# A change to a kernel

A Trainium2 kernel in Tile for eight cores. Each change is traced through the code before it is run; then its result is given, and at the end why.

## The inputs

From the reference program:

~~~python
kernel_name = 'mk_seq_preln_d1_jaxref_r4_1f2186'
~~~

The reference program's inputs, by name, type and shape, before any split over the cores:

~~~text
L0_attn_x: bfloat16 [1, 4096, 512]
L0_attn_A_log: bfloat16 [512, 16]
L0_attn_D: bfloat16 [512]
L0_attn_x_proj_w: bfloat16 [160, 512]
L0_attn_dt_proj_w: bfloat16 [512, 128]
L0_attn_dt_proj_b: bfloat16 [512]
L0_ffn_router_logits: bfloat16 [512, 8]
L0_ffn_gating_einsum: bfloat16 [8, 2, 512, 512]
L0_ffn_linear: bfloat16 [8, 512, 512]
L0_ffn_per_expert_scale: bfloat16 [8]
L0_ffn_router_scale: bfloat16 [512]
~~~

## The kernel

This version passes the check below. Lines that stand in the diff are not repeated here, as marked.

~~~python
import concourse.tile as tile
import concourse.bass as bass
from concourse import mybir
# ... lines 4 to 15 stand in the diff
        "L0_ffn_gating_einsum": (MESH, None, None, None),
    }
def kernel(tc, ins, outs):
    nc = tc.nc
# ... lines 20 to 300 stand in the diff
~~~

## The check

Each version is built for the chip and then run in the instruction-level simulator with its race detector on. The run must end, and the outputs must be finite and agree with the reference within bounds. A version can fail by a data race, a semaphore race, a deadlock, NaN or inf, wrong values, a read of memory that it has not written, or a refusal by the build. The simulator fills memory that was never written with NaN and refuses most reads of bytes that still belong to an earlier tile. Tile gives a tile its slot at its first write; tiles of one tag take their slots in the order in which the code first writes them, while other ready work may be reordered; a deadlock over slots is found when the kernel is built.

## Change 1, to the kernel above

~~~diff
--- before.py
+++ after.py
@@ -4,12 +4,15 @@
 from concourse.kernels.custom_comms.mesh import tile_mesh_allgather_device, tile_mesh_alltoall_device
 F32 = mybir.dt.float32
 BF = mybir.dt.bfloat16
-I32 = mybir.dt.int32
 OP = mybir.AluOpType
 AF = mybir.ActivationFunctionType
 AX = mybir.AxisListType
+ET = mybir.EngineType
 G = [list(range(8))]
 MESH = ("core_a", "core_b", "hbm")
+CH = [128, 128, 128, 128]
+NC = len(CH)
+BASE = [8 * sum(CH[:c]) for c in range(NC)]
 def input_shard_spec():
     return {
         "L0_attn_A_log": (MESH, None),
@@ -20,281 +23,442 @@
     x = ins["L0_attn_x"]
     out = outs[0]
     pid = nc.sync.partition_id()
-    with tc.sbuf_pool(name="w", bufs=1) as W, tc.sbuf_pool(name="per", bufs=1) as S:
-        pro_cm = tc.sbuf_pool(name="pro", bufs=1)
-        P = pro_cm.__enter__()
-        nhalf = S.tile([128, 1], F32, name="nhalf")
+    dld = [nc.dram_tensor(f"dld{c}", [64, 8, n], F32) for c, n in enumerate(CH)]
+    bcd = [nc.dram_tensor(f"bcd{c}", [32, 8, n], F32) for c, n in enumerate(CH)]
+    ogd = [nc.dram_tensor(f"ogd{c}", [n, 8, 512], BF) for c, n in enumerate(CH)]
+    with tc.sbuf_pool(name="w", bufs=1) as W, tc.sbuf_pool(name="sc", bufs=2) as A:
+        early_cm = tc.sbuf_pool(name="early", bufs=1)
+        E = early_cm.__enter__()
+        xb = W.tile([128, NC, 512], BF, name="xb")
+        wx = E.tile([128, 512], BF, name="wx")
+        wbc = E.tile([32, 512], BF, name="wbc")
+        wdt = E.tile([128, 4, 128], BF, name="wdt")
+        brow = W.tile([1, 8, 2, 64], BF, name="brow")
+        gl = E.tile([128, 8, 512], BF, name="gl")
+        dbc = W.tile([128, 512], BF, name="dbc")
+        alog = E.tile([8, 128], BF, name="alog")
+        rw = E.tile([128, 4, 8], BF, name="rw")
+        rs = E.tile([4, 128], BF, name="rs")
+        pes = W.tile([128, 8], BF, name="pes")
+        def ldx(c):
+            n = CH[c]
+            nc.sync.dma_start(out=xb[0:n, c, :], in_=x[0, bass.ds(pid * n + BASE[c], n), :])
+        nc.scalar.dma_start(out=wx[:], in_=ins["L0_attn_x_proj_w"][0:128, :])
+        nc.scalar.dma_start(out=wdt[:], in_=ins["L0_attn_dt_proj_w"].rearrange("(a p) r -> p a r", p=128))
+        ldx(0)
+        nc.sync.dma_start(out=wbc[:], in_=ins["L0_attn_x_proj_w"][128:160, :])
+        for k in range(2):
+            nc.sync.dma_start(out=brow[:, :, k, :], in_=ins["L0_attn_dt_proj_b"].rearrange("(o s d) -> o s d", o=1, s=8))
+        nc.sync.dma_start(out=gl[:], in_=ins["L0_ffn_gating_einsum"][0].rearrange("g (a p) f -> p (g a) f", p=128))
+        nc.sync.dma_start(out=alog[:], in_=ins["L0_attn_A_log"].rearrange("(j d) n -> j (d n)", j=8))
+        nc.sync.dma_start(out=dbc[:], in_=ins["L0_attn_D"][:].partition_broadcast(128))
+        for c in range(1, NC):
+            ldx(c)
+        nc.sync.dma_start(out=rw[:], in_=ins["L0_ffn_router_logits"].rearrange("(a p) e -> p a e", p=128))
+        nc.sync.dma_start(out=rs[:], in_=ins["L0_ffn_router_scale"].rearrange("(a p) -> a p", p=128))
+        nc.sync.dma_start(out=pes[:], in_=ins["L0_ffn_per_expert_scale"][:].partition_broadcast(128))
+        nhalf = W.tile([128, 1], F32, name="nhalf")
+        idb = W.tile([128, 128], BF, name="idb")
+        idf = W.tile([128, 128], F32, name="idf")
+        seld = W.tile([128, 8, 128], BF, name="seld")
+        idd = W.tile([128, 2, 128], BF, name="idd")
+        sel32 = W.tile([128, 4, 32], F32, name="sel32")
+        ones = W.tile([1, 128], BF, name="ones")
         nc.vector.memset(nhalf[:], -0.5)
-        def rsqrt(o, i, eps):
-            nc.vector.tensor_scalar(o, i, eps, None, OP.add)
-            nc.gpsimd.tensor_tensor(o, o, nhalf[:], OP.pow)
-        xb = P.tile([128, 4, 512], BF, name="xb")
-        for q in range(4):
-            nc.sync.dma_start(out=xb[:, q, :], in_=x[0, bass.ds(pid * 128 + q * 1024, 128), :])
-        wx = P.tile([128, 512], BF, name="wx")
-        wbc = P.tile([64, 512], BF, name="wbc")
-        wdt = P.tile([128, 4, 128], BF, name="wdt")
-        nc.scalar.dma_start(out=wx[:], in_=ins["L0_attn_x_proj_w"][0:128, :])
-        nc.scalar.dma_start(out=wbc[0:32, :], in_=ins["L0_attn_x_proj_w"][128:160, :])
-        nc.scalar.dma_start(out=wbc[32:64, :], in_=ins["L0_attn_x_proj_w"][128:160, :])
-        nc.scalar.dma_start(out=wdt[:], in_=ins["L0_attn_dt_proj_w"].rearrange("(a p) r -> p a r", p=128))
-        alog = P.tile([8, 128], BF, name="alog")
-        nc.scalar.dma_start(out=alog[:], in_=ins["L0_attn_A_log"].rearrange("(j d) n -> j (d n)", j=8))
-        bt = P.tile([8, 2, 64], BF, name="bt")
-        for k in range(2):
-            nc.scalar.dma_start(out=bt[:, k, :], in_=ins["L0_attn_dt_proj_b"].rearrange("(s d) -> s d", s=8))
-        gl = P.tile([128, 8, 512], BF, name="gl")
-        nc.sync.dma_start(out=gl[:], in_=ins["L0_ffn_gating_einsum"][0].rearrange("g (a p) f -> p (g a) f", p=128))
-        rw = P.tile([128, 4, 8], BF, name="rw")
-        nc.scalar.dma_start(out=rw[:], in_=ins["L0_ffn_router_logits"].rearrange("(a p) e -> p a e", p=128))
-        rs = P.tile([4, 128], BF, name="rs")
-        nc.scalar.dma_start(out=rs[:], in_=ins["L0_ffn_router_scale"].rearrange("(a p) -> a p", p=128))
-        dbc = P.tile([128, 512], BF, name="dbc")
-        nc.scalar.dma_start(out=dbc[:], in_=ins["L0_attn_D"][:].partition_broadcast(128))
-        pes = S.tile([128, 8], BF, name="pes")
-        nc.scalar.dma_start(out=pes[:], in_=ins["L0_ffn_per_expert_scale"][:].partition_broadcast(128))
-        lin = W.tile([128, 8, 4, 512], BF, name="lin")
-        for e in range(8):
-            nc.sync.dma_start(out=lin[:, e], in_=ins["L0_ffn_linear"][e].rearrange("(a p) f -> p a f", p=128))
-        idb = S.tile([128, 128], BF, name="idb")
-        idf = S.tile([128, 128], F32, name="idf")
-        seld = S.tile([128, 8, 128], BF, name="seld")
-        selb = S.tile([64, 2, 128], BF, name="selb")
-        idd = P.tile([128, 2, 128], BF, name="idd")
-        sel8 = S.tile([128, 8], F32, name="sel8")
-        if True:
-            C = P
-            it = C.tile([128, 128], F32, name="it")
-            t1 = C.tile([128, 1024], BF, name="t1")
-            kw = dict(allow_small_or_imprecise_dtypes=True)
-            nc.gpsimd.iota(it[:, 0:128], pattern=[[-1, 128]], base=0, channel_multiplier=1, **kw)
-            nc.vector.tensor_scalar(idf[:], it[:, 0:128], 0.0, None, OP.is_equal)
-            nc.vector.tensor_copy(idb[:], idf[:])
-            it2 = C.tile([128, 2, 2, 64], F32, name="it2")
-            nc.gpsimd.iota(it2[:], pattern=[[-64, 2], [0, 2], [-1, 64]], base=0, channel_multiplier=1, **kw)
-            nc.vector.tensor_scalar(idd[:], it2[:].rearrange("p a b c -> p a (b c)"), 0.0, None, OP.is_equal)
-            it3 = C.tile([128, 8, 8, 16], BF, name="it3")
+        nc.vector.memset(ones[:], 1.0)
+        kw = dict(allow_small_or_imprecise_dtypes=True)
+        it = E.tile([128, 128], F32, name="it")
+        nc.gpsimd.iota(it[:], pattern=[[-1, 128]], base=0, channel_multiplier=1, **kw)
+        nc.vector.tensor_scalar(idf[:], it[:], 0.0, None, OP.is_equal)
+        nc.vector.tensor_copy(idb[:], idf[:])
+        it2 = E.tile([128, 2, 2, 64], F32, name="it2")
+        nc.gpsimd.iota(it2[:], pattern=[[-64, 2], [0, 2], [-1, 64]], base=0, channel_multiplier=1, **kw)
+        nc.vector.tensor_scalar(idd[:], it2[:].rearrange("p a b c -> p a (b c)"), 0.0, None, OP.is_equal)
+        def consts():
+            t1 = E.tile([128, 1024], BF, name="t1")
+            it3 = E.tile([128, 8, 8, 16], BF, name="it3")
             nc.gpsimd.iota(it3[:], pattern=[[-8, 8], [-1, 8], [0, 16]], base=0, channel_multiplier=1, **kw)
             i3 = it3[:].rearrange("p a b c -> p (a b c)")
-            sd = seld[:].rearrange("p a b -> p (a b)")
             nc.vector.tensor_scalar(t1[:], i3, 0.0, None, OP.is_equal)
-            nc.vector.scalar_tensor_tensor(sd, i3, 64.0, t1[:], OP.is_equal, OP.add)
-            it4 = C.tile([64, 2, 8, 16], F32, name="it4")
-            nc.gpsimd.iota(it4[:], pattern=[[-16, 2], [0, 8], [-1, 16]], base=0, channel_multiplier=1, **kw)
-            i4 = it4[:].rearrange("p a b c -> p (a b c)")
-            nc.vector.tensor_scalar(t1[0:64, 0:256], i4, 0.0, None, OP.is_equal)
-            nc.vector.scalar_tensor_tensor(selb[:].rearrange("p a b -> p (a b)"), i4, 32.0, t1[0:64, 0:256], OP.is_equal, OP.add)
-            it5 = C.tile([128, 8], F32, name="it5")
-            nc.gpsimd.iota(it5[:], pattern=[[-16, 8]], base=0, channel_multiplier=1, **kw)
-            nc.vector.tensor_scalar(t1[:, 0:8], it5[:], 0.0, None, OP.is_ge)
-            nc.vector.scalar_tensor_tensor(sel8[:], it5[:], 15.0, t1[:, 0:8], OP.is_le, OP.mult)
-        wxT = P.tile([128, 4, 128], BF, name="wxT")
-        wbcT = P.tile([128, 4, 64], BF, name="wbcT")
-        wdtT = P.tile([128, 8, 2, 64], BF, name="wdtT")
-        asc = S.tile([128, 8], F32, name="asc")
-        bias = P.tile([128, 8], F32, name="bias")
-        rwf = S.tile([128, 4, 8], F32, name="rwf")
+            nc.vector.scalar_tensor_tensor(seld[:].rearrange("p a b -> p (a b)"), i3, 64.0, t1[:], OP.is_equal, OP.add)
+            it5 = E.tile([128, 4, 32], F32, name="it5")
+            t2 = E.tile([128, 128], F32, name="t2")
+            nc.gpsimd.iota(it5[:], pattern=[[128, 4], [-16, 32]], base=0, channel_multiplier=1, **kw)
+            i5 = it5[:].rearrange("p a b -> p (a b)")
+            nc.vector.tensor_scalar(t2[:], i5, 0.0, None, OP.is_ge)
+            nc.vector.scalar_tensor_tensor(sel32[:].rearrange("p a b -> p (a b)"), i5, 15.0, t2[:], OP.is_le, OP.mult)
+        wxT = W.tile([128, 4, 128], BF, name="wxT")
+        wbcT = W.tile([128, 4, 32], BF, name="wbcT")
+        wdtT = W.tile([128, 8, 2, 64], BF, name="wdtT")
+        asc = W.tile([128, 8], F32, name="asc")
+        rwf = W.tile([128, 4, 8], F32, name="rwf")
         wg = W.tile([128, 8, 4, 1024], BF, name="wg")
-        xd = S.tile([128, 4, 512], F32, name="xd")
-        recd = S.tile([128, 8, 512], BF, name="recd")
-        recu = S.tile([128, 8, 512], BF, name="recu")
-        recb = S.tile([64, 8, 512], BF, name="recb")
-        with tc.psum_pool(name="pps", bufs=1) as PP:
-            uh = P.tile([128, 4, 512], BF, name="uh")
-            ul = P.tile([128, 4, 512], BF, name="ul")
-            for q in range(4):
-                st = P.tile([128, 6], F32, name="st", bufs=4)
-                mv = P.tile([128, 2], F32, name="mv", bufs=4)
-                rstd = P.tile([128, 1], F32, name="rstd", bufs=4)
-                nc.vector.bn_stats(st[:], xb[:, q, :])
-                nc.vector.bn_aggr(mv[:], st[:])
-                rsqrt(rstd[:], mv[:, 1:2], 1e-5)
-                u = P.tile([128, 512], F32, name="u", bufs=2)
-                nc.vector.tensor_scalar(u[:], xb[:, q, :], mv[:, 0:1], rstd[:], OP.subtract, OP.mult)
-                nc.scalar.copy(uh[:, q, :], u[:])
-                nc.vector.tensor_sub(ul[:, q, :], u[:], uh[:, q, :])
-                nc.gpsimd.tensor_mul(xd[:, q, :], u[:], dbc[:])
-                nc.gpsimd.tensor_add(xd[:, q, :], xd[:, q, :], xb[:, q, :])
-            tp = PP.tile([128, 4, 128], BF, name="tp", bufs=2)
-            for a in range(4):
-                nc.tensor.transpose(tp[:, a, :], wx[:, a * 128:(a + 1) * 128], idb[:])
-            nc.scalar.copy(wxT[:], tp[:])
-            tp = PP.tile([128, 4, 128], BF, name="tp", bufs=2)
-            for a in range(4):
-                nc.tensor.transpose(tp[:, a, 0:64], wbc[:, a * 128:(a + 1) * 128], idb[0:64, 0:64])
-            nc.scalar.copy(wbcT[:], tp[:, :, 0:64])
-            tp = PP.tile([128, 4, 128], BF, name="tp", bufs=2)
-            for a in range(4):
-                nc.tensor.transpose(tp[:, a, :], wdt[:, a, :], idb[:])
-            for k in range(2):
-                nc.scalar.copy(wdtT[:, :, k, :], tp[:].rearrange("p a (s d) -> p (a s) d", s=2))
-            sm = PP.tile([128, 128], BF, name="sm")
-            nc.tensor.transpose(sm[:, 0:8], alog[:], idb[0:8, 0:8])
-            nc.tensor.transpose(sm[:, 16:24], bt[:].rearrange("p a b -> p (a b)"), idb[0:8, 0:8])
-            nc.tensor.transpose(sm[:, 32:36], rs[:], idb[0:4, 0:4])
-            nc.scalar.activation(asc[:], sm[:, 0:8], AF.Exp)
-            nc.vector.tensor_scalar(asc[:], asc[:], -1.0, None, OP.mult)
-            nc.vector.tensor_copy(bias[:], sm[:, 16:24])
-            rsT = P.tile([128, 4], F32, name="rsT")
-            nc.vector.tensor_scalar(rsT[:], sm[:, 32:36], float(512.0 ** -0.5), None, OP.mult)
-            for a in range(4):
-                nc.vector.tensor_scalar(rwf[:, a, :], rw[:, a, :], rsT[:, a:a + 1], None, OP.mult)
-            uT = P.tile([128, 4, 2, 512], BF, name="uT")
-            for a in range(4):
-                tpu = PP.tile([128, 2, 512], BF, name="tpu", bufs=2)
+        hlast = W.tile([128, 8], F32, name="hlast")
+        with tc.psum_pool(name="qps", bufs=1) as Q:
+            def bank(tag, shape, dt=F32):
+                return Q.tile(shape, dt, name=tag, bufs=2)
+            xds, recus, BCs = {}, {}, {}
+            def prologue(c):
+                n = CH[c]
+                st = A.tile([128, 6], F32, name="st")
+                mv = A.tile([128, 2], F32, name="mv")
+                rstd = A.tile([128, 1], F32, name="rstd")
+                xc = xb[0:n, c, :]
+                nc.vector.bn_stats(st[0:n], xc)
+                nc.vector.bn_aggr(mv[0:n], st[0:n])
+                nc.vector.tensor_scalar(rstd[0:n], mv[0:n, 1:2], 1e-5, None, OP.add)
+                nc.gpsimd.tensor_tensor(rstd[0:n], rstd[0:n], nhalf[0:n], OP.pow)
+                yield
+                u = A.tile([128, 512], F32, name="u", bufs=1)
+                uh = A.tile([128, 512], BF, name="uh", bufs=1)
+                ul = A.tile([128, 512], BF, name="ul", bufs=1)
+                nc.vector.tensor_scalar(u[0:n], xc, mv[0:n, 0:1], rstd[0:n], OP.subtract, OP.mult)
+                nc.scalar.copy(uh[0:n], u[0:n])
+                nc.vector.tensor_sub(ul[0:n], u[0:n], uh[0:n])
+                xd = A.tile([128, 512], F32, name="xd")
+                nc.gpsimd.tensor_mul(xd[0:n], u[0:n], dbc[0:n])
+                nc.gpsimd.tensor_add(xd[0:n], xd[0:n], xc)
+                xds[c] = xd
+                yield
+                uT = A.tile([128, 4, 2, n], BF, name="uT", bufs=1)
                 for k, src in enumerate((uh, ul)):
-                    for q in range(4):
-                        nc.tensor.transpose(tpu[:, k, q * 128:(q + 1) * 128], src[:, q, a * 128:(a + 1) * 128], idb[:])
-                nc.vector.tensor_copy(uT[:, a], tpu[:])
-            ps_r = PP.tile([128, 512], F32, name="psa", bufs=2)
-            ps_b = PP.tile([128, 512], F32, name="psa", bufs=2)
-            for a in range(4):
+                    tp = bank("gp", [128, 4, n], BF)
+                    for a in range(4):
+                        nc.tensor.transpose(tp[:, a, :], src[0:n, a * 128:(a + 1) * 128], idb[0:n, 0:n])
+                    if k:
+                        nc.vector.tensor_copy(uT[:, :, k, :], tp[:])
+                    else:
+                        nc.scalar.copy(uT[:, :, k, :], tp[:])
+                yield
+                ps_r = bank("up", [128, n])
+                ps_b = bank("up", [32, n])
+                for dst, w in ((ps_r, wxT), (ps_b, wbcT)):
+                    for k in range(2):
+                        for a in range(4):
+                            nc.tensor.matmul(dst[:], w[:, a, :], uT[:, a, k, :], start=(a + k == 0), stop=(a + k == 4))
+                drh = A.tile([128, n], BF, name="drh", bufs=1)
+                drl = A.tile([128, n], BF, name="drl", bufs=1)
+                nc.scalar.copy(drh[:], ps_r[:])
+                nc.vector.tensor_sub(drl[:], ps_r[:], drh[:])
+                paybc = A.tile([32, n], F32, name="paybc", bufs=1)
+                nc.scalar.copy(paybc[:], ps_b[:])
+                yield
+                sp = A.tile([128, 8, n], F32, name="sp", bufs=1)
+                payu = A.tile([128, 8, n], BF, name="payu", bufs=1)
+                for hf in range(2):
+                    ps = bank("gp", [128, 4, n])
+                    for i in range(4):
+                        s = 4 * hf + i
+                        nc.tensor.matmul(ps[:, i, :], brow[:, s].rearrange("p a b -> p (a b)"), ones[:, 0:n], start=True, stop=False)
+                        lw = wdtT[:, s].rearrange("p a b -> p (a b)")
+                        nc.tensor.matmul(ps[:, i, :], lw, drh[:], start=False, stop=False)
+                        nc.tensor.matmul(ps[:, i, :], lw, drl[:], start=False, stop=True)
+                    nc.scalar.activation(sp[:, 4 * hf:4 * hf + 4, :], ps[:], AF.Softplus)
+                for hf in range(2):
+                    pu = bank("up", [128, 4, n])
+                    for i in range(4):
+                        s = 4 * hf + i
+                        for k in range(2):
+                            nc.tensor.matmul(pu[:, i, :], idd[:, s % 2, :], uT[:, s // 2, k, :], start=(k == 0), stop=(k == 1))
+                    sl = slice(4 * hf, 4 * hf + 4)
+                    nc.vector.tensor_mul(payu[0:64, sl, :], sp[0:64, sl, :], pu[0:64])
+                    nc.vector.tensor_mul(sp[64:128, sl, :], sp[64:128, sl, :], pu[64:128])
+                tile_mesh_alltoall_device(tc, dld[c][:], sp[0:64], replica_groups=G)
+                yield
+                nc.scalar.copy(payu[64:128], sp[64:128])
+                nc.vector.tensor_sub(payu[64:128], sp[64:128], payu[64:128])
+                recu = A.tile([128, 8, n], BF, name="recu")
+                tile_mesh_allgather_device(tc, bcd[c][:], paybc[:], "R p f -> S p R f", replica_groups=G)
+                tile_mesh_alltoall_device(tc, recu[:], payu[:], replica_groups=G)
+                recus[c] = recu
+                yield
+            def ldbc(c):
+                T = 8 * CH[c]
+                r = []
                 for k in range(2):
-                    nc.tensor.matmul(ps_r[:], wxT[:, a, :], uT[:, a, k, :], start=(a + k == 0), stop=(a + k == 4))
-            for a in range(4):
+                    t = A.tile([128, T], F32, name="Bq" if k == 0 else "Cq")
+                    nc.sync.dma_start(out=t[:], in_=bcd[c][16 * k:16 * k + 16].rearrange("p r t -> p (r t)").unsqueeze(0).broadcast_to([8, 16, T]))
+                    r.append(t)
+                BCs[c] = r
+            def wprep():
+                tp = bank("gp", [128, 4, 128], BF)
+                for a in range(4):
+                    nc.tensor.transpose(tp[:, a, :], wx[:, a * 128:(a + 1) * 128], idb[:])
+                nc.scalar.copy(wxT[:], tp[:])
+                tp = bank("gp", [128, 4, 128], BF)
+                for a in range(4):
+                    nc.tensor.transpose(tp[:, a, :], wdt[:, a, :], idb[:])
                 for k in range(2):
-                    nc.tensor.matmul(ps_b[0:64, :], wbcT[:, a, :], uT[:, a, k, :], start=(a + k == 0), stop=(a + k == 4))
-            drh = P.tile([128, 512], BF, name="drh")
-            drl = P.tile([128, 512], BF, name="drl")
-            nc.scalar.copy(drh[:], ps_r[:])
-            nc.vector.tensor_sub(drl[:], ps_r[:], drh[:])
-            paybc = P.tile([64, 512], BF, name="paybc")
-            nc.scalar.copy(paybc[:], ps_b[0:64, :])
-            nc.vector.tensor_sub(paybc[32:64, :], ps_b[32:64, :], paybc[32:64, :])
-            payd = P.tile([128, 8, 512], BF, name="payd", tag="pay", bufs=2)
-            payu = P.tile([128, 8, 512], BF, name="payu", tag="pay", bufs=2)
-            for s in range(8):
-                delta = P.tile([128, 512], F32, name="delta", bufs=2)
-                duf = P.tile([128, 512], F32, name="duf", bufs=2)
-                ps = PP.tile([128, 512], F32, name="psa", bufs=2)
-                lw = wdtT[:, s].rearrange("p a b -> p (a b)")
-                nc.tensor.matmul(ps[:], lw, drh[:], start=True, stop=False)
-                nc.tensor.matmul(ps[:], lw, drl[:], start=False, stop=True)
-                nc.scalar.activation(delta[:], ps[:], AF.Softplus, bias=bias[:, s:s + 1])
-                nc.scalar.copy(payd[:, s, :], delta[:])
-                nc.gpsimd.tensor_sub(payd[64:128, s, :], delta[64:128, :], payd[64:128, s, :])
-                pu = PP.tile([128, 512], F32, name="pu", bufs=1)
-                for k in range(2):
-                    nc.tensor.matmul(pu[:], idd[:, s % 2, :], uT[:, s // 2, k, :], start=(k == 0), stop=(k == 1))
-                nc.vector.tensor_mul(duf[:], delta[:], pu[:])
-                nc.vector.tensor_copy(payu[:, s, :], duf[:])
-                nc.vector.tensor_sub(payu[64:128, s, :], duf[64:128, :], payu[64:128, s, :])
-            tile_mesh_alltoall_device(tc, recd[:], payd[:], replica_groups=G)
-            tile_mesh_alltoall_device(tc, recu[:], payu[:], replica_groups=G)
-            tile_mesh_allgather_device(tc, recb[:], paybc[:], "R p f -> S p R f", replica_groups=G)
-            wgT = P.tile([128, 4, 1024], BF, name="wgT", tag="pay", bufs=2)
-            for a in range(4):
-                tpu = PP.tile([128, 2, 512], BF, name="tpu", bufs=2)
+                    nc.vector.tensor_copy(wdtT[:, :, k, :], tp[:].rearrange("p a (s d) -> p (a s) d", s=2))
+                tp = bank("up", [128, 4, 32], BF)
+                for a in range(4):
+                    nc.tensor.transpose(tp[:, a, :], wbc[:, a * 128:(a + 1) * 128], idb[0:32, 0:32])
+                nc.scalar.copy(wbcT[:], tp[:])
+            def wprep2():
+                sm = bank("up", [128, 64], BF)
+                nc.tensor.transpose(sm[:, 0:8], alog[:], idb[0:8, 0:8])
+                nc.tensor.transpose(sm[:, 32:36], rs[:], idb[0:4, 0:4])
+                nc.scalar.activation(asc[:], sm[:, 0:8], AF.Exp)
+                nc.vector.tensor_scalar(asc[:], asc[:], -1.0, None, OP.mult)
+                rsT = E.tile([128, 4], F32, name="rsT")
+                nc.vector.tensor_scalar(rsT[:], sm[:, 32:36], float(512.0 ** -0.5), None, OP.mult)
+                for a in range(4):
+                    nc.vector.tensor_scalar(rwf[:, a, :], rw[:, a, :], rsT[:, a:a + 1], None, OP.mult)
+            wgT = E.tile([128, 4, 1024], BF, name="wgT")
+            def wgate(a):
+                tpu = Q.tile([128, 2, 512], BF, name="du")
                 for m in range(8):
                     nc.tensor.transpose(tpu[:, m // 4, (m % 4) * 128:(m % 4 + 1) * 128], gl[:, m, a * 128:(a + 1) * 128], idb[:])
                 nc.vector.tensor_copy(wgT[:, a, :], tpu[:].rearrange("p a b -> p (a b)"))
-            tile_mesh_allgather_device(tc, wg[:].rearrange("p r a h -> p r (a h)"), wgT[:].rearrange("p a h -> p (a h)"),
-                                       "R p f -> S p R f", replica_groups=G)
-        pro_cm.__exit__(None, None, None)
-        with tc.sbuf_pool(name="sc", bufs=2) as A, tc.psum_pool(name="qps", bufs=1) as Q:
-            hlast = S.tile([128, 8], F32, name="hlast")
-            yrs = {}
-            def scan(q):
-                Bq = A.tile([128, 1024], F32, name="Bq", bufs=1)
-                Cq = A.tile([128, 1024], F32, name="Cq", bufs=1)
-                for k, dst in enumerate((Bq, Cq)):
-                    for g in range(2):
-                        ps = Q.tile([128, 512], F32, name="dl", bufs=2)
-                        nc.tensor.matmul(ps[:], selb[:, k, :], recb[:, 4 * g:4 * g + 4, q * 128:(q + 1) * 128], start=True, stop=True)
-                        nc.scalar.copy(dst[:, g * 512:(g + 1) * 512], ps[:])
-                yps = Q.tile([128, 8, 64], F32, name="yps", bufs=1)
-                for j in range(8):
-                    dA = A.tile([128, 1024], F32, name="dA")
-                    du = Q.tile([128, 1024], F32, name="du", bufs=1)
-                    for g in range(2):
-                        ps = Q.tile([128, 512], F32, name="dl", bufs=2)
-                        nc.tensor.matmul(ps[:], seld[:, j, :], recd[:, 4 * g:4 * g + 4, q * 128:(q + 1) * 128], start=True, stop=True)
-                        nc.scalar.activation(dA[:, g * 512:(g + 1) * 512], ps[:], AF.Exp, scale=asc[:, j:j + 1])
-                        nc.tensor.matmul(du[:, g * 512:(g + 1) * 512], seld[:, j, :], recu[:, 4 * g:4 * g + 4, q * 128:(q + 1) * 128], start=True, stop=True)
-                    dbu = A.tile([128, 1024], F32, name="dbu")
-                    nc.vector.tensor_mul(dbu[:], du[:], Bq[:])
-                    h = A.tile([128, 1024], F32, name="h")
-                    nc.vector.tensor_tensor_scan(h[:], dA[:], dbu[:], 0.0 if q == 0 else hlast[:, j:j + 1], OP.mult, OP.add)
-                    nc.gpsimd.tensor_copy(hlast[:, j:j + 1], h[:, 1023:1024])
-                    nc.gpsimd.tensor_mul(h[:], h[:], Cq[:])
-                    for b in range(8):
-                        nc.tensor.matmul(yps[:, b, j * 8:(j + 1) * 8], h[:, b * 128:(b + 1) * 128], sel8[:], start=True, stop=True, skip_group_check=True)
-                ysb = A.tile([128, 8, 64], F32, name="ysb", bufs=1)
-                nc.scalar.copy(ysb[:], yps[:])
-                yr = A.tile([128, 8, 64], F32, name="yr")
-                tile_mesh_alltoall_device(tc, yr[:], ysb[:], replica_groups=G)
-                yrs[q] = yr
-            def moe(q):
-                yr = yrs[q]
+                tile_mesh_allgather_device(tc, wg[:, :, a, :], wgT[:, a, :], "R p f -> S p R f", replica_groups=G, stream="w")
+            steps = [(c, j) for c in range(NC) for j in range(8)]
+            X, Y, DU, yps, yrs = {}, {}, {}, {}, {}
+            def ld(s):
+                if s >= len(steps):
+                    return
+                c, j = steps[s]
+                T = 8 * CH[c]
+                if j == 0:
+                    ldbc(c)
+                X[s] = A.tile([128, T], F32, name="X", bufs=5)
+                nc.sync.dma_start(out=X[s][:], in_=dld[c][8 * j:8 * j + 8].rearrange("p r t -> p (r t)").unsqueeze(1).broadcast_to([8, 16, T]))
+            def duB(s):
+                if s >= len(steps):
+                    return
+                c, j = steps[s]
+                n = CH[c]
+                DU[s] = Q.tile([128, 8 * n], F32, name="du")
+                for g in range(2):
+                    nc.tensor.matmul(DU[s][:, g * 4 * n:(g + 1) * 4 * n], seld[:, j, :], recus[c][:, 4 * g:4 * g + 4, :], start=True, stop=True)
+            def ex(s):
+                if s >= len(steps):
+                    return
+                c, j = steps[s]
+                nc.scalar.activation(X[s][:], X[s][:], AF.Exp, scale=asc[:, j:j + 1])
+            def db(s):
+                if s >= len(steps):
+                    return
+                c, j = steps[s]
+                Y[s] = A.tile([128, 8 * CH[c]], F32, name="Y", bufs=3)
+                nc.vector.tensor_mul(Y[s][:], DU[s][:], BCs[c][0][:])
+            def sc(s):
+                c, j = steps[s]
+                T = 8 * CH[c]
+                nc.vector.tensor_tensor_scan(Y[s][:], X[s][:], Y[s][:], 0.0 if c == 0 else hlast[:, j:j + 1], OP.mult, OP.add)
+                if c < NC - 1:
+                    nc.scalar.copy(hlast[:, j:j + 1], Y[s][:, T - 1:T])
+            def pm(s):
+                c, j = steps[s]
+                nc.gpsimd.tensor_mul(X[s][:], Y[s][:], BCs[c][1][:])
+            def ns(s):
+                if s < 0:
+                    return
+                c, j = steps[s]
+                n = CH[c]
+                if j == 0:
+                    yps[c] = Q.tile([128, 2, 2 * n], F32, name="y")
+                for g in range(4):
+                    nc.tensor.matmul(yps[c][32 * g:32 * g + 32, j // 4, :], sel32[:, j % 4, :], X[s][:, g * 2 * n:(g + 1) * 2 * n],
+                                     start=(j % 4 == 0), stop=(j % 4 == 3), tile_position=(0, 32 * g), skip_group_check=True)
+            M = {}
+            def post(c):
+                n = CH[c]
+                ysb = A.tile([128, 2, 2 * n], F32, name="u2T", bufs=1)
+                nc.scalar.copy(ysb[:], yps[c][:])
+                yT = bank("gp", [128, 2, 2, 128])
+                for jh in range(2):
+                    for tb in range(2):
+                        nc.tensor.transpose(yT[0:n, jh, tb, :], ysb[:, jh, tb * n:(tb + 1) * n], idf[:])
+                yt = A.tile([128, 8, 64], F32, name="yt", bufs=1)
+                for jh in range(2):
+                    nc.scalar.copy(yt[0:n, :, jh * 32:(jh + 1) * 32].rearrange("p (g t) c -> p t g c", t=2),
+                                   yT[0:n, jh].rearrange("p t (g c) -> p t g c", g=4))
+                yr = A.tile([128, 8, 64], F32, name="yr", bufs=1)
+                tile_mesh_alltoall_device(tc, yr[0:n], yt[0:n], replica_groups=G)
+                yield
+                yield
                 x1 = A.tile([128, 512], F32, name="x1")
-                nc.vector.tensor_add(x1[:], yr[:].rearrange("p a b -> p (a b)"), xd[:, q, :])
                 st = A.tile([128, 6], F32, name="st")
                 mv = A.tile([128, 2], F32, name="mv")
                 rstd = A.tile([128, 1], F32, name="rstd")
                 r2 = A.tile([128, 1], F32, name="r2")
-                nc.vector.bn_stats(st[:], x1[:])
-                nc.vector.bn_aggr(mv[:], st[:])
-                rsqrt(rstd[:], mv[:, 1:2], 1e-5)
-                nc.vector.tensor_mul(r2[:], mv[:, 1:2], rstd[:])
-                nc.vector.tensor_mul(r2[:], r2[:], rstd[:])
-                rsqrt(r2[:], r2[:], 1e-6)
-                u2 = A.tile([128, 512], F32, name="u2", bufs=1)
-                nc.vector.tensor_scalar(u2[:], x1[:], mv[:, 0:1], rstd[:], OP.subtract, OP.mult)
-                tps = Q.tile([128, 4, 128], F32, name="mp", bufs=3)
-                for a in range(4):
-                    nc.tensor.transpose(tps[:, a, :], u2[:, a * 128:(a + 1) * 128], idf[:])
-                u2T = A.tile([128, 4, 128], F32, name="u2T", bufs=1)
-                u2b = A.tile([128, 4, 128], BF, name="u2b")
+                nc.vector.tensor_add(x1[0:n], yr[0:n].rearrange("p a b -> p (a b)"), xds[c][0:n])
+                nc.vector.bn_stats(st[0:n], x1[0:n])
+                nc.vector.bn_aggr(mv[0:n], st[0:n])
+                nc.vector.tensor_scalar(rstd[0:n], mv[0:n, 1:2], 1e-5, None, OP.add)
+                nc.gpsimd.tensor_tensor(rstd[0:n], rstd[0:n], nhalf[0:n], OP.pow)
+                yield
+                u2 = A.tile([128, 512], F32, name="u", bufs=1)
+                nc.vector.tensor_scalar(u2[0:n], x1[0:n], mv[0:n, 0:1], rstd[0:n], OP.subtract, OP.mult)
+                nc.vector.tensor_mul(r2[0:n], mv[0:n, 1:2], rstd[0:n])
+                nc.vector.tensor_mul(r2[0:n], r2[0:n], rstd[0:n])
+                nc.vector.tensor_scalar(r2[0:n], r2[0:n], 1e-6, None, OP.add)
+                nc.gpsimd.tensor_tensor(r2[0:n], r2[0:n], nhalf[0:n], OP.pow)
+                tps = bank("gp", [128, 4, n])
+                for a in range(4):
+                    nc.tensor.transpose(tps[:, a, :], u2[0:n, a * 128:(a + 1) * 128], idf[0:n, 0:n])
+                u2T = A.tile([128, 4, n], F32, name="u2T", bufs=1)
+                u2b = A.tile([128, 4, n], BF, name="u2b")
                 nc.scalar.copy(u2T[:], tps[:])
-                nc.vector.tensor_copy(u2b[:], u2T[:])
-                lps = Q.tile([128, 8], F32, name="mp", bufs=3)
-                for a in range(4):
-                    nc.tensor.matmul(lps[:], u2T[:, a, :], rwf[:, a, :], start=(a == 0), stop=(a == 3))
+                nc.scalar.copy(u2b[:], tps[:])
+                yield
+                lps = bank("up", [128, 8])
+                for a in range(4):
+                    nc.tensor.matmul(lps[0:n], u2T[:, a, :], rwf[:, a, :], start=(a == 0), stop=(a == 3))
                 lg = A.tile([128, 16], F32, name="lg")
                 mx = A.tile([128, 8], F32, name="mx")
                 nm = A.tile([128, 1], F32, name="nm")
                 rep = A.tile([128, 16], F32, name="rep")
-                ex = A.tile([128, 8], F32, name="ex")
+                exx = A.tile([128, 8], F32, name="exx")
                 wt = A.tile([128, 8], F32, name="wt")
                 sm = A.tile([128, 1], F32, name="sm")
-                nc.vector.memset(lg[:, 8:16], -3e38)
-                nc.vector.tensor_scalar(lg[:, 0:8], lps[:], r2[:], None, OP.mult)
-                nc.vector.max(mx[:], lg[:, 0:8])
-                nc.vector.tensor_scalar(nm[:], mx[:, 0:1], -1.0, None, OP.mult)
-                nc.vector.memset(mx[:, 2:8], -3e38)
-                nc.vector.match_replace(rep[:], mx[:], lg[:], 3e38)
-                nc.scalar.activation(ex[:], lg[:, 0:8], AF.Exp, bias=nm[:])
-                nc.vector.tensor_tensor(wt[:], rep[:, 0:8], lg[:, 0:8], OP.not_equal)
-                nc.vector.tensor_mul(wt[:], wt[:], ex[:])
-                nc.vector.reduce_sum(sm[:], wt[:], axis=AX.X)
-                nc.vector.reciprocal(sm[:], sm[:])
-                nc.vector.scalar_tensor_tensor(wt[:], wt[:], sm[:], pes[:], OP.mult, OP.mult)
-                for e in range(8):
-                    gp = Q.tile([128, 4, 128], F32, name="mp", bufs=3)
-                    up = Q.tile([128, 4, 128], F32, name="mp", bufs=3)
-                    for k, dst in enumerate((gp, up)):
-                        for m in range(4):
-                            for a in range(4):
-                                c = k * 512 + m * 128
-                                nc.tensor.matmul(dst[:, m, :], wg[:, e, a, c:c + 128], u2b[:, a, :], start=(a == 0), stop=(a == 3))
-                    ge = A.tile([128, 512], BF, name="ge")
-                    ac = A.tile([128, 4, 128], BF, name="ac")
-                    nc.scalar.activation(ge[:], gp[:].rearrange("p a b -> p (a b)"), AF.Gelu_apprx_tanh)
-                    nc.vector.tensor_mul(ac[:].rearrange("p a b -> p (a b)"), up[:].rearrange("p a b -> p (a b)"), ge[:])
-                    op = Q.tile([128, 512], F32, name="mp", bufs=3)
-                    for m in range(4):
-                        nc.tensor.matmul(op[:], ac[:, m, :], lin[:, e, m, :], start=(m == 0), stop=(m == 3))
-                    nc.vector.scalar_tensor_tensor(x1[:], op[:], wt[:, e:e + 1], x1[:], OP.mult, OP.add)
-                ob = A.tile([128, 512], BF, name="ob")
-                nc.vector.tensor_copy(ob[:], x1[:])
-                og = A.tile([128, 8, 512], BF, name="og", bufs=1)
-                tile_mesh_allgather_device(tc, og[:], ob[:], "R p f -> S p R f", replica_groups=G)
-                nc.sync.dma_start(out=out[0, q * 1024:(q + 1) * 1024, :].rearrange("(r p) f -> p r f", p=128), in_=og[:])
-            scan(0)
-            scan(1)
-            moe(0)
-            scan(2)
-            moe(1)
-            scan(3)
-            moe(2)
-            moe(3)
+                nc.vector.memset(lg[0:n, 8:16], -3e38)
+                nc.vector.tensor_scalar(lg[0:n, 0:8], lps[0:n], r2[0:n], None, OP.mult)
+                nc.vector.max(mx[0:n], lg[0:n, 0:8])
+                nc.vector.tensor_scalar(nm[0:n], mx[0:n, 0:1], -1.0, None, OP.mult)
+                nc.vector.memset(mx[0:n, 2:8], -3e38)
+                nc.vector.match_replace(rep[0:n], mx[0:n], lg[0:n], 3e38)
+                nc.scalar.activation(exx[0:n], lg[0:n, 0:8], AF.Exp, bias=nm[0:n])
+                nc.vector.tensor_tensor(wt[0:n], rep[0:n, 0:8], lg[0:n, 0:8], OP.not_equal)
+                nc.vector.tensor_mul(wt[0:n], wt[0:n], exx[0:n])
+                nc.vector.reduce_sum(sm[0:n], wt[0:n], axis=AX.X)
+                nc.vector.reciprocal(sm[0:n], sm[0:n])
+                nc.vector.scalar_tensor_tensor(wt[0:n], wt[0:n], sm[0:n], pes[0:n], OP.mult, OP.mult)
+                wtp = bank("up", [8, n])
+                nc.tensor.transpose(wtp[:], wt[0:n], idf[0:n, 0:n])
+                wT = A.tile([8, n], BF, name="wT", bufs=1)
+                nc.vector.tensor_copy(wT[:], wtp[:])
+                wb = A.tile([128, 8, n], BF, name="wb")
+                for hf in range(2):
+                    wbp = bank("up", [128, 4, n])
+                    for i in range(4):
+                        e = 4 * hf + i
+                        nc.tensor.matmul(wbp[:, i, :], idb[0:8, e:e + 1].broadcast_to([8, 128]), wT[:], start=True, stop=True)
+                    nc.scalar.copy(wb[:, 4 * hf:4 * hf + 4, :], wbp[:])
+                M[c] = dict(x1=x1, u2b=u2b, wb=wb)
+                experts.extend((c, e) for e in range(8))
+                yield
+            experts, GU, ACT_ = [], {}, {}
+            def uw(k):
+                c, e = k
+                m = M[c]
+                n = CH[c]
+                t = A.tile([128, 4, n], BF, name="u2w", bufs=3)
+                nc.gpsimd.tensor_mul(t[:], m["u2b"][:], m["wb"][:, e:e + 1, :].broadcast_to([128, 4, n]))
+                m[e] = t
+            def gu(k):
+                c, e = k
+                m = M[c]
+                n = CH[c]
+                gp = bank("gp", [128, 4, n])
+                up = bank("up", [128, 4, n])
+                for kk, (dst, src) in enumerate(((gp, m["u2b"]), (up, m[e]))):
+                    for h in range(4):
+                        for a in range(4):
+                            o = kk * 512 + h * 128
+                            nc.tensor.matmul(dst[:, h, :], wg[:, e, a, o:o + 128], src[:, a, :], start=(a == 0), stop=(a == 3))
+                GU[k] = (gp, up)
+            def act(k):
+                c, e = k
+                n = CH[c]
+                gp, up = GU.pop(k)
+                ge = A.tile([128, 4, n], BF, name="ge")
+                ub = A.tile([128, 4, n], BF, name="ub")
+                nc.scalar.activation(ge[:], gp[:], AF.Gelu_apprx_tanh)
+                nc.scalar.copy(ub[:], up[:])
+                ACT_[k] = (ge, ub)
+            def mul(k):
+                c, e = k
+                n = CH[c]
+                ge, ub = ACT_.pop(k)
+                ac = A.tile([128, 4, n], BF, name="ac")
+                nc.vector.tensor_mul(ac[:], ub[:], ge[:])
+                ACT_[k] = ac
+            def dn(k):
+                c, e = k
+                n = CH[c]
+                ac = ACT_.pop(k)
+                if e == 0:
+                    M[c]["acc"] = Q.tile([128, 512], F32, name="acc")
+                acc = M[c]["acc"]
+                for h in range(4):
+                    nc.tensor.matmul(acc[0:n], ac[:, h, :], lin[:, e, h, :], start=(e == 0 and h == 0), stop=(e == 7 and h == 3), skip_group_check=True)
+                if e == 7:
+                    ob = A.tile([128, 512], BF, name="ob", bufs=1)
+                    nc.vector.tensor_add(ob[0:n], acc[0:n], M[c]["x1"][0:n])
+                    tile_mesh_allgather_device(tc, ogd[c][:], ob[0:n], "R p f -> S p R f", replica_groups=G)
+                    nc.sync.dma_start(out=out[0, BASE[c]:BASE[c] + 8 * n, :].rearrange("(r p) f -> p r f", p=n), in_=ogd[c][:])
+            p0 = prologue(0)
+            next(p0)
+            next(p0)
+            wprep()
+            for _ in p0:
+                pass
+            consts()
+            wprep2()
+            for a in range(4):
+                wgate(a)
+            early_cm.__exit__(None, None, None)
+            lin_cm = tc.sbuf_pool(name="lin", bufs=1, reuse_waits="tile")
+            L = lin_cm.__enter__()
+            lin = L.tile([128, 8, 4, 512], BF, name="lin")
+            for s in range(3):
+                ld(s)
+            for e in range(8):
+                nc.scalar.dma_start(out=lin[:, e], in_=ins["L0_ffn_linear"][e].rearrange("(a p) f -> p a f", p=128))
+            man = tc.manual_schedule(engines={ET.PE, ET.Activation, ET.DVE, ET.Pool, ET.SP})
+            man.__enter__()
+            tasks = []
+            def run_tasks():
+                for t in list(tasks):
+                    if next(t, "end") == "end":
+                        tasks.remove(t)
+            ex(0)
+            duB(0)
+            db(0)
+            NS = len(steps)
+            pend, cur, s = [], [], 0
+            while True:
+                scanning = s < NS
+                if not scanning and not (tasks or experts or cur or pend):
+                    break
+                even = s % 2 == 0
+                if scanning:
+                    ld(s + 3)
+                if even:
+                    pend, cur = cur, experts[:2]
+                    del experts[:2]
+                    if scanning:
+                        ex(s + 1)
+                        ex(s + 2)
+                    for k in pend:
+                        mul(k)
+                    if pend:
+                        dn(pend[0])
+                    for k in cur:
+                        uw(k)
+                if not even and len(cur) > 1:
+                    gu(cur[1])
+                if not even and len(pend) > 1:
+                    dn(pend[1])
+                if scanning:
+                    duB(s + 1)
+                    ns(s - 1)
+                    sc(s)
+                    pm(s)
+                    db(s + 1)
+                elif s == NS:
+                    ns(s - 1)
+                if even and cur:
+                    gu(cur[0])
+                if not even:
+                    for k in cur:
+                        act(k)
+                if s % 8 == 0 and 8 <= s <= NS:
+                    tasks.append(post(s // 8 - 1))
+                if s % 8 == 0 and s // 8 + 1 < NC and scanning:
+                    tasks.append(prologue(s // 8 + 1))
+                run_tasks()
+                s += 1
+            man.__exit__(None, None, None)
+            lin_cm.__exit__(None, None, None)
~~~

### Trace

1. The hunks, in order.
- Hunk 1 drops `I32`, adds `ET`, and sets `CH` to four 128-token chunks, so `NC` = 4 and `BASE` = 0, 1024, 2048, 3072.
- Hunk 2, DRAM: `dld`, `bcd` and `ogd` per chunk.
- Pools: W, "sc", "early" (later replaced by "lin"), and PSUM pool "qps" with tags gp, up, du, y, acc.
- Constants: `selb` and `sel8` go; `sel32`, `ones` and `brow` arrive.
- Prologue: a generator per chunk. Delta goes in fp32 through `dld`, B/C in fp32 through `bcd`, and du as bf16 hi/lo in `recu`.
- Scan: `ld`, `duB`, `ex`, `db`, `sc`, `pm`, `ns` over 32 steps, X bufs=5, Y bufs=3.
- Tail: `post`, the expert functions, and a manually scheduled loop on five engines.

2. SBUF bytes per partition.
- W: `wg` 65536, `xb` 4096, `brow`/`seld`/`wdtT` 2048 each, `dbc` and `wxT` 1024 each, `idf`/`idd`/`sel32` 512 each, `idb`/`ones`/`wbcT` 256 each, `rwf` 128, four small tiles 128. Sum 80384.
- "sc": X 20480, Y 12288, Bq and Cq 16384, `sp` 4096, `payu` 2048, `recu` 4096, `xd` 4096, `u`/`uh`/`ul` 4096, `uT` 2048, `drh`/`drl` 512, `paybc` 512, u2T 2048, `yt`/`yr` 4096, `x1` 4096, `u2b` 2048, `wb` 4096, u2w 3072, `ge`/`ub`/`ac` 6144, `ob` 1024, `wT` 256, small statistics 832. Sum 98368.
- "lin": 32768. The total is 211520. The Trainium skill's SBUF page gives about 208 KiB usable, so about 1,300 bytes remain. "early" is 26720, below "lin". The printed tiles fit; any staging inside the collectives is not printed.

3. PSUM: gp 2 banks, up 2, du [128,1024] fp32 2, y [128,2,256] fp32 1, acc 1. That is 8, exactly the eight banks. `duB` writes 512 columns per matmul, one bank each.

4. Does `ns` lose sums through start flags? For j=0..3 the four matmuls accumulate into columns 0-255, and j=4 starts columns 256-511 in the same bank and quadrants. The Trainium skill's PSUM page says a first matmul clears bits, not data. The j=0..3 group finished at j=3, so its sums stay. The outputs at `32 * g` are separate column tiles, not row tiles. Closed.

5. Constants and layouts. `sel32` is 1 where 0 <= 128a + p - 16b <= 15, so b = 8a + p//16: eight channels for each of four j values, and `post` reads `(j%4)*8 + d` back in that order. X has partition d*16 + state from `.unsqueeze(1).broadcast_to([8, 16, T])`; B and C use `.unsqueeze(0)`, state innermost. `payu` rows 0-63 are the bf16 product, and rows 64-127 become product minus its bf16 copy, which `seld` adds back through its 64 offset. These agree.

6. Slots. X: at step s, `ld(s + 3)` needs the slot of X[s-2], whose last read `ns(s-2)` was in step s-1; X[s-1]..X[s+3] make five. Y[s+1] replaces Y[s-2], already past `pm`. DU[s] is read by `db(s)` in step s-1, before `duB(s + 1)`. `y` for chunk c is first written at s=8c+1, after `post(c-1)` copied it at s=8c. These close.

7. Can gp run out? At s=18, `gu(cur[0])` leaves one gp tile live until `act` at s=19, while prologue(3) writes two gp tiles in its third stage. Each is copied out within that stage, so one free slot can serve both in turn if slots come from a free pool. A strict rotation would instead wait on the later `act`, a deadlock. The pool is described as free slots, so this stays a lesser possibility.

8. When is `bcd[1]` written? The prologue yields six times:
- next 1: statistics
- next 2: `u`, `xd`
- next 3: `uT`
- next 4: `ps_r`, `paybc`
- next 5: `sp`, then `tile_mesh_alltoall_device(tc, dld[c][:], sp[0:64], ...)`
- next 6: `tile_mesh_allgather_device(tc, bcd[c][:], paybc[:], ...)` and `recu`

`tasks.append(prologue(s // 8 + 1))` runs at s=0 and `run_tasks()` follows in the same trip. Nexts 1 to 6 therefore fall at s=0,1,2,3,4,5, each at the end of its trip.

9. When is `bcd[1]` read? The trip at s=5 begins with `ld(s + 3)`, which is `ld(8)`. `steps[8]` is (1, 0), so `if j == 0: ldbc(c)` issues the two DMAs `in_=bcd[c][16 * k:16 * k + 16]...` with c=1. The `run_tasks()` carrying next 6 comes at the end of this same trip. Thus the read is written before the only write of `bcd[1]`. `dld[1]` is safe by one trip: its all-to-all is at s=4.

10. Can a dependency reverse this? A tracked dependency goes by traced order: here the read is first and the gather second, so tracking can only make the gather wait for the read. SP is also in the manual schedule's engine set. No earlier writer of `bcd[1]` exists; prologue(0) wrote `bcd[0]`, a different tensor. Chunk 0 is sound because `for _ in p0: pass` exhausts its prologue before `ld(0)`.

11. Middle and last chunk: prologue(2) starts at s=8 and gathers at the end of s=13, whereas `ld(16)` opens s=13. Prologue(3) gathers at s=21, and `ld(24)` opens s=21. All three later chunks read B and C early.

12. Consequence. Tiles Bq and Cq are written by DMA, so they count as written tiles, but their bytes come from DRAM filled with NaN. At s=7 `db(8)` does `nc.vector.tensor_mul(Y[s][:], DU[s][:], BCs[c][0][:])`; Y[8] is NaN, `sc(8)` carries it on, and `pm(8)` multiplies by a NaN Cq. From there it reaches `yps[1]`, `x1` and `out`. The remote writes of the gather could be reported against this early read as a race if the collective's ready signal does not wait for it; its body is not printed.

13. Remaining places: `post` and the experts read `xds`, `wb` and `lin` after their writers in program order; `hlast` is written by `sc` eight steps before its next use. Nothing further is found there.

14. Ranking: the early read of `bcd[1]` is certain on every schedule, since traced order fixes it. The gp rotation and the tight SBUF total would come first, at build, but neither is shown to fail. Unwritten DRAM is copied as NaN rather than refused as another tile's bytes, so the forecast is NaN on the way, with a never-written-read report or a race as the nearer alternatives.

Verdict before the run: it produces NaN or inf (chance of passing: 6 in 100).

### Result

The version produced NaN or inf.

~~~text
concourse.bass_interp.WorkerFailure: Worker process crashed during simulation: 1 (exit code 1), 2 (exit code 1), 4 (exit code 1), 5 (exit code 1), 6 (exit code 1), 7 (exit code 1), 8 (exit code 1)
Worker 1 raised bass_rust.NonfiniteError: bcd1 has 131072 nan elements, 100%
(The other workers' errors are in this exception's `raised`, and on stderr.)
~~~

## Trying a fix

Steps 8 to 11 found it: `ldbc(1)` opens trip 5, the gather ends it. Worker 1's `bcd1` count, 131072, is one broadcast read, 8 * 16 * 1024, all unwritten. The gather must be traced before `ld(8)`; the fifth stage supplies that for every later chunk.

~~~diff
--- before.py
+++ after.py
@@ -164,4 +164,5 @@
                     nc.vector.tensor_mul(payu[0:64, sl, :], sp[0:64, sl, :], pu[0:64])
                     nc.vector.tensor_mul(sp[64:128, sl, :], sp[64:128, sl, :], pu[64:128])
+                tile_mesh_allgather_device(tc, bcd[c][:], paybc[:], "R p f -> S p R f", replica_groups=G)
                 tile_mesh_alltoall_device(tc, dld[c][:], sp[0:64], replica_groups=G)
                 yield
@@ -169,5 +170,4 @@
                 nc.vector.tensor_sub(payu[64:128], sp[64:128], payu[64:128])
                 recu = A.tile([128, 8, n], BF, name="recu")
-                tile_mesh_allgather_device(tc, bcd[c][:], paybc[:], "R p f -> S p R f", replica_groups=G)
                 tile_mesh_alltoall_device(tc, recu[:], payu[:], replica_groups=G)
                 recus[c] = recu
~~~

`paybc` is ready after stage four, so `bcd[1]`, `bcd[2]` and `bcd[3]` are gathered in trips 4, 12 and 20, one trip before their loads in 5, 13 and 21. `dld` already has that order, and `recu` is first read by `duB` two trips later. No tile or byte is added. The risk is a collective race or wrong values that the NaN hid, since the collectives' bodies are not printed; the chance stays fairly high. Chance of passing: 82 in 100.

The patched version passed the check.

The run confirms the order: with the gather into `bcd[1]` now traced in trip 4, in the same stage as the all-to-all into `dld[1]`, `bcd[1]` is written before `ldbc(1)`, and the outputs pass. It was not run on a chip. The patch cures the fault. It gives up the later place of the B/C gather, now ahead of the `dld` all-to-all in the same stage, and keeps the prefetch three steps ahead. `ld(s + 3)` placed after `run_tasks()` is another place to mend.

## Why change 1 failed

The rule comes from the code: the writer must stand before the reader in traced order, because dependency tracking by that order can only hold a later gather behind an earlier read. Before the change, the one gather into `recb` stood in straight-line code ahead of `scan(0)`, so every read followed it. On a chip the run would be harmed too: the DMA would load whatever DRAM held before as B and C, and the scan would use it (not run).

The trace in hindsight. Steps 8 and 9 decided it, and both hold. One clause of step 14 is false, and step 12 leans on it: the unwritten DRAM was not copied on as NaN, since the read of `bcd1` itself was stopped. Step 12's path through `db(8)` to `out` was not reached, and its race doubt rested on an unprinted collective body. Step 7's `gp` rotation and step 2's slack of about 1,300 bytes were left open. The failing run got past the build, and the patched version keeps the same tiles and passes, so both doubts are settled for this check.

To carry over. When a generator advanced once per loop trip produces a buffer that a prefetch in the same loop reads ahead, count the advances to the write and compare its place within the trip with the prefetch, for every buffer the prefetch reads; here `dld[1]` was in time and `bcd[1]` was not.
